# A change to a kernel

A Trainium2 kernel in raw Bass for eight cores. Each change is traced through the code before it is run; then its result is given, and at the end why.

## The inputs

From the reference program:

~~~python
kernel_name = 'mk_sandwich_d1_jaxref_4096_65b789'
def setup_inputs(seed: int = 0):
    np.random.seed(seed)
    _w = jnp.asarray
    def _L0_attn_setup():
        import jax, jax.numpy as jnp
        import numpy as np
        IN_FEATURES = 4096
        OUT_FEATURES = 4096
        WEIGHT_SPARSITY = 0.9
        key = jax.random.key(seed)
        kx, kw, km, kb = jax.random.split(key, 4)
        x = jax.random.normal(kx, (4, 2048, IN_FEATURES), dtype=jnp.float32)
        dense_w = jax.random.normal(kw, (OUT_FEATURES, IN_FEATURES), dtype=jnp.float32)
        mask = jax.random.uniform(km, (OUT_FEATURES, IN_FEATURES)) >= WEIGHT_SPARSITY
        weight = dense_w * mask.astype(jnp.float32)
        bias = jax.random.uniform(kb, (OUT_FEATURES,), dtype=jnp.float32)
        return {'x': x, 'weight': weight, 'bias': bias}
    _L0_attn_in = _L0_attn_setup()
    def _L0_ffn_setup():
        import jax, jax.numpy as jnp
        import numpy as np
        B, S, D, O, E, R = (2, 4096, 4096, 4096, 8, 16)
        TOP_K = 2
        SCALING = 32.0 / 16.0
        key = jax.random.key(seed)
        k = jax.random.split(key, 6)
        x = jax.random.normal(k[0], (B, S, D), dtype=jnp.float32)
        W_base = jax.random.normal(k[1], (O, D), dtype=jnp.float32) * 0.02
        b_base = jax.random.normal(k[2], (O,), dtype=jnp.float32) * 0.02
        W_router = jax.random.normal(k[3], (E, D), dtype=jnp.float32) * 0.01
        lora_A = jax.random.normal(k[4], (E, R, D), dtype=jnp.float32) * (1.0 / np.sqrt(D))
        lora_B = jax.random.normal(k[5], (E, O, R), dtype=jnp.float32) * 0.02
        return {'x': x, 'W_base': W_base, 'b_base': b_base, 'W_router': W_router, 'lora_A': lora_A, 'lora_B': lora_B}
    _L0_ffn_in = _L0_ffn_setup()
    _d = {
        "L0_attn_x": _L0_attn_in["x"],
        "L0_attn_weight": _L0_attn_in["weight"],
        "L0_attn_bias": _L0_attn_in["bias"],
        "L0_ffn_W_base": _L0_ffn_in["W_base"],
        "L0_ffn_b_base": _L0_ffn_in["b_base"],
        "L0_ffn_W_router": _L0_ffn_in["W_router"],
        "L0_ffn_lora_A": _L0_ffn_in["lora_A"],
        "L0_ffn_lora_B": _L0_ffn_in["lora_B"],
    }
    _x0 = _d["L0_attn_x"]
    _d["L0_attn_x"] = jax.random.normal(jax.random.fold_in(jax.random.key(seed), 1), (4, 4096, 4096), dtype=_x0.dtype)
    del _x0
    return _d
~~~

## The kernel

This version passes the check below. Parts that the changes do not touch are left out, as marked.

~~~python
import numpy as np
from contextlib import ExitStack
import concourse.bass as bass
import concourse.mybir as mybir
from concourse.bass_utils import run_bass_kernel_spmd
F32 = mybir.dt.float32
BF16 = mybir.dt.bfloat16
AF = mybir.ActivationFunctionType
ALU = mybir.AluOpType
AX = mybir.AxisListType
D = 4096
TOK = 2048
C = 512
KT = D // 128
OC = D // 128
G2 = 1024
NG = KT // 2
NCORES = 8
EPS = 1e-5
SCALING = 2.0
HPOS = 30
SKEW = 12
SCR_A = 16
SCR_F = 12
FOLD = True
HILO = True
PRE = True
HEAD = False
LAG = 2 if HEAD else 0
PA = 12
FIN_A = PA + 1
FIN_B = 2 * PA + 2
P2A = list(range(14, 22))
NW = 5
NX = 3
NZ = 2
NQ = 2
def build_steps():
    steps = []
    def stage(s, kind, order, pair, lora_pair):
        ls = 0
        for oc in order:
            if lora_pair is not None and ls == HPOS:
                steps.append((s, ls, "H", 0, lora_pair))
                ls += 1
            steps.append((s, ls, kind, oc, pair))
            ls += 1
    plain = list(range(OC))
    stage(0, "A", plain, (0, 1), None)
    stage(1, "A", plain[OC - SCR_A:] + plain[:OC - SCR_A], (2, 3), (0, 1))
    stage(2, "F", plain, (0, 1), (2, 3))
    ls = 0
    for oc in range(OC - SKEW):
        steps.append((3, ls, "F", oc, (2, 3)))
        ls += 1
    for c in (2, 3):
        for oc in range(OC - SKEW, OC):
            steps.append((3, ls, "F", oc, (c,)))
            ls += 1
    return steps
STEPS = build_steps()
NSTEP = len(STEPS)
def build_units():
    units = [[] for _ in STEPS]
    of, place, n = {}, {}, 0
    for i, (s, ls, kind, oc, chunks) in enumerate(STEPS):
        if kind == "H":
            continue
        pairs = [(c, oc) for c in chunks]
        if FOLD and i < 2:
            pairs = [(i, 0), (i, 1)]
        if FOLD and i in (2, 3):
            pairs = [(i - 2, 2), (i - 2, 3)]
        for c, o in pairs:
            k = place.get((kind, c), 0)
            place[(kind, c)] = k + 1
            units[i].append((n, c, o, k))
            of[(kind, c, k)] = n
            n += 1
    return units, of
UNITS, UNIT_OF = build_units()
POS = {(st[0], o): u[3] for st, us in zip(STEPS, UNITS) for u in us for o in (u[2],)}
UNITS_BY = [sum(len(u) for u in UNITS[:i + 1]) for i in range(NSTEP)]
H_BY = [sum(1 for st in STEPS[:i + 1] if st[2] == "H") for i in range(NSTEP)]
FIRST = 2 if FOLD else 0
BG = {0: (2, 3), 1: (0, 1), 2: (2, 3), 3: (0, 1)}
def build_nc():
    nc = bass.Bass("TRN2", target_bir_lowering=False)
    xd = nc.dram_tensor("xT", [4, 8, 128, 2048], F32, kind="ExternalInput").ap()
    wA = nc.dram_tensor("wA", [OC, 2, 128, 2048], F32, kind="ExternalInput").ap()
    wF = nc.dram_tensor("wF", [OC, 2, 128, 2176], F32, kind="ExternalInput").ap()
    aT = nc.dram_tensor("aT", [2, 128, 2176], F32, kind="ExternalInput").ap()
    bi = nc.dram_tensor("bi", [128, 64], F32, kind="ExternalInput").ap()
    idm = nc.dram_tensor("idm", [128, 128], F32, kind="ExternalInput").ap()
    outd = nc.dram_tensor("out", [4, NG, 128, G2], F32, kind="ExternalOutput").ap()
    yd = nc.dram_tensor("yd", [4, NG, 128, G2], F32, kind="Internal").ap()
    zd = nc.dram_tensor("zd", [2, 4, NG, 128, G2], BF16, kind="Internal").ap()
    wsA = nc.dram_tensor("wsA", [max(SCR_A, 1), 2, 128, 2048], BF16, kind="Internal").ap()
    wsF = nc.dram_tensor("wsF", [max(SCR_F, 1), 2, 128, 2176], BF16, kind="Internal").ap()
    with ExitStack() as _es:
        def sb(name, shape, dt):
            return _es.enter_context(nc.sbuf_tensor(name, shape, dt))
        def ps(name):
            return _es.enter_context(nc.psum_tensor(name, [128, C], F32))
        def sem(name):
            return _es.enter_context(nc.semaphore(name))
        def sems(name, n):
            return [sem(f"{name}{i}") for i in range(n)]
        U = [sb(f"U{c}_", [128, KT * C], BF16) for c in range(4)]
        W = [sb(f"w{i}_", [128, 2176], BF16) for i in range(NW)]
        zst = [[sb(f"zst{p}{i}_", [128, G2], BF16) for i in range(2)] for p in range(2)]
        sqe = [sb(f"sqe{i}_", [128, C], BF16) for i in range(4)]
        accS = [sb(f"accS{p}_", [128, C], F32) for p in range(2)]
        accQ = [sb(f"accQ{p}_", [128, C], F32) for p in range(2)]
        bgS = sb("bgS", [128, C], F32)
        bgQ = sb("bgQ", [128, C], F32)
        xr = [sb(f"xr{i}_", [128, G2], F32) for i in range(NX)]
        zr = [sb(f"zr{i}_", [128, G2], BF16) for i in range(NZ)]
        sqb = [sb(f"sqb{i}_", [128, G2], BF16) for i in range(NQ)]
# ... lines 120 to 137 left out
        P = [ps(f"P{i}_") for i in range(4)]
# ... lines 139 to 148 left out
        mm_unit = sem("mm_unit")
        z_ev = sem("z_ev")
        acc_ok = sem("acc_ok")
        z_out = [sems(f"z_out{p}_", 2) for p in range(2)]
        xr_in = sems("xr_in", NX)
        xr_out = sems("xr_out", NX)
        zr_in = sems("zr_in", NZ)
        y_ok = sem("y_ok")
        bg_a = sem("bg_a")
# ... lines 158 to 179 left out
        def col(t, k):
            return t[:, k * C:(k + 1) * C]
        def grp(t, g):
            return t[:, g * G2:(g + 1) * G2]
        def two(t):
            return t.rearrange("p (a c) -> p a c", c=C)
        def y_early(g):
            t = U[2 if g < NG // 2 else 0][:].bitcast(F32)
            return t[:, g % (NG // 2) * G2:(g % (NG // 2) + 1) * G2]
        def both(row):
            return row[:].unsqueeze(1).to_broadcast([128, 2, C])
        LN = {}
        for s, kind in ((-1, "x"), (0, "x"), (1, "z"), (1, "y"), (2, "z"), (2, "y"),
                        (3, "z")):
            pair = (0, 1) if s == -1 else BG[s]
            for c in pair:
                LN[(s, kind, c)] = len(LN)
        LN[(4, "z", 2)] = len(LN)
        LN[(4, "z", 3)] = len(LN)
        RING = {}
# ... lines 200 to 206 left out
        YN = dict(RING)
        for g in range(NG):
            YN.setdefault((4, 3, g), len(YN))
        SQ = {}
        for s, pair in ((-1, (0, 1)), (0, (2, 3)), (1, (0, 1)), (2, (2, 3))):
            for c in pair:
                for g in range(NG):
                    SQ[(s, c, g)] = len(SQ)
        def pass1(s, ls):
            a, b = BG[s]
            if 1 <= ls <= PA:
                return [(a, g) for g in range(NG * (ls - 1) // PA, NG * ls // PA)]
            if FIN_A < ls < FIN_B:
                q = ls - FIN_A
                return [(b, g) for g in range(NG * (q - 1) // PA, NG * q // PA)]
            return []
        def pass2(s, ls):
            a, b = BG[s]
            if ls in P2A:
                k = P2A.index(ls)
                return [(a, g) for g in range(NG * k // len(P2A), NG * (k + 1) // len(P2A))]
            if FIN_B <= ls < FIN_B + 4:
                return [(b, 4 * (ls - FIN_B) + g) for g in range(4)]
            return []
        END2 = OC
        def outs(ls):
            if 1 <= ls <= 8:
                return [(3, 0, 2 * (ls - 1)), (3, 0, 2 * ls - 1)]
            if 9 <= ls <= 16:
                return [(3, 1, 2 * (ls - 9)), (3, 1, 2 * ls - 17)]
            if SKEW and ls > END2:
                g = 2 * (ls - END2 - 1)
                return [(4, 2, g), (4, 2, g + 1)] if g < NG else []
            return []
        def early_in(ls):
            if END2 < ls <= END2 + NG // 2:
                return [ls - END2 - 1]
            if END2 + NG // 2 < ls:
                k = NG // 2 + 3 * (ls - END2 - NG // 2 - 1)
                return range(k, min(k + 3, NG))
            return []
        LEFT = []
        done = [r for ls in range(OC + SKEW) for r in outs(ls)]
        for c in (2, 3):
            for g in range(NG):
                if (4, c, g) not in done:
                    LEFT.append((4, c, g))
        def kept(i):
            s, ls, kind, oc, chunks = STEPS[i]
            return s == 0 and oc >= OC - SCR_A or kind == "F" and s == 2 and oc >= OC - SCR_F
        KEPT_BY = {}
        for i in range(NSTEP):
            for j in (2 * i, 2 * i + 1):
                KEPT_BY[j] = (KEPT_BY.get(j - NW, 0)) + kept(i)
        def tensor_program(t):
            def stats(s, kind, c):
                n = LN[(s, kind, c)]
                p = c % 2
                if n >= 2:
                    t.wait_ge(st_a, n - 1)
                    t.wait_ge(var_ok, n - 1)
                if HILO:
                    if kind == "y":
                        t.matmul(psM[p][:], onesf[32 * c:32 * c + 1, :],
                                 mxrow[32 * c:32 * c + 1, :], start=True, stop=True)
                    t.wait_ge(hl_ok, n - 1)
                    if kind != "y":
                        for j in range(2):
                            t.matmul(psM[p][:], onesb[:], col(sqb[0], j), start=(j == 0),
                                     stop=(j == 1))
                    for j in range(2):
                        m = t.matmul(psE[p][:], onesb[:], col(sqb[1], j), start=(j == 0),
                                     stop=(j == 1))
                    m.then_inc(st_pe, 1)
                elif kind == "y":
                    t.matmul(psM[p][:], onesf[32 * c:32 * c + 1, :], mxrow[32 * c:32 * c + 1, :],
                             start=True, stop=True)
                    t.wait_ge(bgq_ok, SQ[(s, c, NG - 1)] + 1 - 2 * NG)
                    t.matmul(psE[p][:], onesf[:], bgQ[:], start=True,
                             stop=True).then_inc(st_pe, 1)
                elif kind == "x":
                    t.wait_ge(bgq_ok, SQ[(s, c, NG - 1)] + 1 - 2 * NG)
                    t.matmul(psM[p][:], onesf[:], bgS[:], start=True, stop=True)
                    t.matmul(psE[p][:], onesf[:], bgQ[:], start=True,
                             stop=True).then_inc(st_pe, 1)
                else:
                    t.wait_ge(acc_ok, UNIT_OF[("A" if s == 1 or s == 2 and c > 1 else "F",
                                               c, OC - 1)] + 1)
                    t.matmul(psM[p][:], onesf[:], accS[p][:], start=True, stop=True)
                    t.matmul(psE[p][:], onesf[:], accQ[p][:], start=True,
                             stop=True).then_inc(st_pe, 1)
            def head_stats(c):
                p = c % 2
                for g in range(NG):
                    n = SQ[(-1, c, g)]
                    t.wait_ge(bg_a, n + 1)
                    for j in range(2):
                        k = 2 * g + j
                        t.matmul(psM[p][:], onesb[:], col(U[c], k),
                                 start=(k == 0), stop=(k == KT - 1))
                        m = t.matmul(psE[p][:], onesb[:], col(sqb[n % NQ], j),
                                     start=(k == 0), stop=(k == KT - 1))
                    m.then_inc(hd_pe, 1)
            def head_raw(c):
                p = c % 2
                for g in range(NG + LAG):
                    if g < NG:
                        if g % 2 == 0:
                            t.wait_ge(ux_in[c][g // 2], 16)
                        for k in (2 * g, 2 * g + 1):
                            for o in range(2):
# ... lines 318 to 325 left out
                                if k == KT - 1:
                                    m.then_inc(mm_unit, 1)
                    if g >= LAG:
                        n = SQ[(-1, c, g - LAG)]
                        t.wait_ge(bg_a, n + 1)
                        if HEAD and c == 0 and g - LAG == NG - 1:
                            t.wait_ge(hs_ok, 1)
                            t.matmul(psM[p][:], onesf[:], bgS[:], start=True, stop=True)
                        for j in range(2):
                            k = 2 * (g - LAG) + j
                            if not (HEAD and c == 0):
                                t.matmul(psM[p][:], onesb[:], col(U[c], k),
                                         start=(k == 0), stop=(k == KT - 1))
# ... lines 339 to 346 left out
                                             W[2 * o + k // 16][:, k % 16 * 128:
                                                                (k % 16 + 1) * 128],
                                             onesb[:, 0:1], start=(k == 0), stop=(k == KT - 1))
                        m.then_inc(ws_pe, 1)
            def half(i, kh, chunk_no):
                s, ls, kind, oc, chunks = STEPS[i]
                j = 2 * i + kh
                c = chunks[chunk_no]
                wt = W[j % NW]
                if kind == "H":
                    bank = psE[c % 2]
                else:
                    n = UNIT_OF[(kind, c, POS[(s, oc)])]
                    bank = P[n % 4]
                    if kh == 0 and n >= 4:
                        t.wait_ge(z_ev, n - 3)
                if chunk_no == 0 or i == FIRST:
                    t.wait_ge(w_in[j % NW], 16 * (j // NW + 1))
                for q in range(16):
                    k = 16 * kh + q
                    if i == FIRST and k % 2 == 0:
                        t.wait_ge(u_ok, NG * c + k // 2 + 1)
                    m = t.matmul(bank[:], wt[:, q * 128:(q + 1) * 128], col(U[c], k),
                                 start=(k == 0), stop=(k == KT - 1 and kind != "F"))
                last = chunk_no == len(chunks) - 1
                if kind == "H":
                    return
                if kh == 0:
                    if last:
                        m.then_inc(w_half, 1)
                elif kind == "A":
                    m.then_inc(mm_unit, 1)
                elif kind == "F":
                    t.matmul(bank[:], wt[:, 2048:2176], hp[c][:], start=False,
                             stop=True).then_inc(mm_unit, 1)
            def gated(c):
                for ii in (2, 3):
                    t.wait_ge(z_ev, UNIT_OF[("A", c, ii)] - 3)
                for kh in range(2):
                    for q in range(16):
                        k = 16 * kh + q
                        if k % 2 == 0:
                            t.wait_ge(u_ok, NG * c + k // 2 + 1)
                        for ii in (2, 3):
                            m = t.matmul(P[UNIT_OF[("A", c, ii)] % 4][:],
                                         W[(2 * ii + kh) % NW][:, q * 128:(q + 1) * 128],
                                         col(U[c], k), start=(k == 0), stop=(k == KT - 1))
                            if k == 15:
                                m.then_inc(w_half, 1)
                            if k == KT - 1:
                                m.then_inc(mm_unit, 1)
            def logits(i, c, last):
                for tt in range(4):
                    e = (c % 2) * 32 + tt * 8
                    for k in range(KT):
                        m = t.matmul(psM[0][:, e:e + 8],
                                     U[c][:, k * C + tt * 128:k * C + (tt + 1) * 128],
                                     W[(2 * i + k // 16) % NW][:, 2048 + k % 16 * 8:
                                                               2056 + k % 16 * 8],
                                     start=(k == 0), stop=(k == KT - 1))
                if last:
                    m.then_inc(h_mm, 1)
            def spread_weights(c, nth, tgt, last):
                for tt in range(4):
                    j = (c % 2) * 4 + tt
                    m = t.matmul(tgt[:, tt * 128:(tt + 1) * 128],
                                 sqb[0][:, j * 128:(j + 1) * 128], ident[:],
                                 start=True, stop=True)
                if last:
                    m.then_inc(wer_pe, 1)
# ... lines 417 to 420 left out
                head_raw(1)
            else:
                head_stats(0)
            for i in range(FIRST, NSTEP):
                s, ls, kind, oc, chunks = STEPS[i]
                if i == FIRST and not FOLD:
                    half(i, 0, 0)
                    half(i, 1, 0)
                    head_stats(1)
                    half(i, 0, 1)
                    half(i, 1, 1)
                    continue
                if FOLD and i in (2, 3):
                    if i == 2:
                        for ii in (2, 3):
                            half(ii, 0, 0)
                            half(ii, 1, 0)
                        gated(1)
                    continue
                if ls == 0 and s in (1, 2, 3):
                    if s == 1:
                        t.wait_ge(u_ok, 4 * NG)
                    else:
                        t.wait_ge(hp_ok, 2 * (s - 1))
                if kind == "H":
# ... lines 446 to 448 left out
                for kh in range(2):
                    for no in range(len(chunks)):
                        half(i, kh, no)
                    if kh == 0 and s < 3:
                        if ls == FIN_A:
                            stats(s, "x" if s == 0 else "y", BG[s][0])
                        if ls == FIN_B:
                            stats(s, "x" if s == 0 else "y", BG[s][1])
                    if kh == 0 and ls == 0 and s in (1, 2, 3):
                        stats(s, "z", BG[s][0])
                if ls == 0 and s in (1, 2, 3):
                    stats(s, "z", BG[s][1])
                if kind == "H":
                    logits(i, chunks[0], False)
                    logits(i, chunks[1], True)
                if s in (1, 2) and ls == HPOS + 1:
                    t.wait_ge(wx_ok, s)
                    spread_weights(BG[s][0], s, psM[1], False)
                    spread_weights(BG[s][1], s, psM[0], True)
                if SKEW and s == 3 and ls == END2:
                    stats(4, "z", 2)
            if not SKEW:
                stats(4, "z", 2)
            stats(4, "z", 3)
        def vector_program(v):
            count = [0]
            def held(inst):
                count[0] += 1
                inst.then_inc(v_self, 1)
            def settle():
                v.wait_ge(v_self, count[0])
            def accumulate(tgt, src, first):
                if first:
                    held(v.tensor_copy(tgt, src))
                else:
                    held(v.tensor_add(tgt, tgt, src))
            def unit_sums(n, c, oc, k, stage):
                p = c % 2
                z = col(U[c - 2], oc) if stage == 3 else col(zst[p][(k // 2) % 2], k % 2)
                v.wait_ge(z_ev, n + 1)
                settle()
                accumulate(accS[p][:], z, k == 0)
                if k == 0:
                    v.tensor_copy(accQ[p][:], sqe[n % 4][:]).then_inc(acc_ok, 1)
                else:
                    if n > 0:
                        v.wait_ge(acc_ok, n)
                    v.tensor_add(accQ[p][:], accQ[p][:], sqe[n % 4][:]).then_inc(acc_ok, 1)
            def split(s, kind, c):
                if not HILO:
                    return
                n = LN[(s, kind, c)]
                if n >= 3:
                    v.wait_ge(st_pe, n - 2)
                settle()
                sums = [(1, bgQ)] if kind == "y" else [(0, bgS), (1, bgQ)]
                if kind == "z":
                    sums = [(0, accS[c % 2]), (1, accQ[c % 2])]
                    v.wait_ge(acc_ok, UNIT_OF[("A" if s == 1 or s == 2 and c > 1 else "F",
                                               c, OC - 1)] + 1)
                else:
                    v.wait_ge(bgq_ok, SQ[(s, c, NG - 1)] + 1 - 2 * NG)
                for k, acc in sums:
                    held(v.tensor_copy(col(sqb[k], 0), acc[:]))
                settle()
                for k, acc in sums:
                    m = v.tensor_sub(col(sqb[k], 1), acc[:], col(sqb[k], 0))
                    if k == 1:
                        m.then_inc(hl_ok, 1)
                    else:
                        held(m)
            def variance(s, kind, c):
                n = LN[(s, kind, c)]
                v.wait_ge(st_a, n + 1)
                v.tensor_sub(var[:], psE[c % 2][:], var[:]).then_inc(var_ok, 1)
            def ring_y(s, c, g, from_ring):
                zt = zr[ZR[(s, c, g)] % NZ][:] if from_ring else grp(U[c - 2], g)
                if from_ring:
                    v.wait_ge(zr_in[ZR[(s, c, g)] % NZ], 16 * (ZR[(s, c, g)] // NZ + 1))
                held(v.tensor_sub(two(zt), two(zt), both(mb[c % 2])))
                settle()
                held(v.tensor_mul(two(zt), two(zt), both(ib[c % 2])))
                settle()
                if (s, c, g) in RING:
                    r = RING[(s, c, g)]
                    v.wait_ge(xr_in[r % NX], 16 * (r // NX + 1))
                    yt = xr[r % NX][:]
                else:
                    v.wait_ge(yp_in[g], 16)
                    yt = y_early(g)
                v.tensor_add(yt, yt, zt).then_inc(y_ok, 1)
            def square_sums(s, c, g, with_sum):
                n = SQ[(s, c, g)]
                v.wait_ge(bg_a, n + 1)
                for j in range(2):
                    settle()
# ... lines 545 to 553 left out
            def unfold(n, c, o):
                v.wait_ge(mm_unit, n + 1)
                v.wait_ge(ws_a, 1)
                held(v.scalar_tensor_tensor(P[n][:], mb[c][:], wsn[:, o:o + 1], P[n][:],
                                            ALU.mult, ALU.add))
                settle()
                v.tensor_mul(P[n][:], P[n][:], ib[c][:]).then_inc(fix_ok, 1)
            def normalise(c, g):
                held(v.tensor_sub(two(grp(U[c], g)), two(grp(U[c], g)), both(mb[c % 2])))
                settle()
                v.tensor_mul(two(grp(U[c], g)), two(grp(U[c], g)),
                             both(ib[c % 2])).then_inc(u_ok, 1)
            def route(s):
                def e8(t):
                    return t[:].rearrange("p (a e) -> p a e", e=8)
                def spread(t):
                    return t[:].unsqueeze(2).to_broadcast([128, 8, 8])
# ... lines 571 to 616 left out
            for i in range(NSTEP):
                s, ls, kind, oc, chunks = STEPS[i]
                if s in (1, 2, 3) and ls == 1:
                    variance(s, "z", BG[s][0])
                    variance(s, "z", BG[s][1])
                if i > 0:
                    for n, c, o, k in UNITS[i - 1]:
                        unit_sums(n, c, o, k, STEPS[i - 1][0])
                if s in (1, 2, 3) and ls == 0:
                    split(s, "z", BG[s][0])
                    split(s, "z", BG[s][1])
                if s < 3:
                    groups = pass1(s, ls)
                    for c, g in groups:
                        if s > 0:
                            if g == 0:
                                v.wait_ge(ib_ok, LN[(s, "z", c)] + 1)
                            ring_y(s, c, g, True)
                        if g > 0:
                            square_sums(s, c, g - 1, s == 0)
                    if groups and groups[-1][1] == NG - 1:
                        square_sums(s, groups[-1][0], NG - 1, s == 0)
                        split(s, "x" if s == 0 else "y", groups[-1][0])
                    kind2 = "x" if s == 0 else "y"
                    if ls == FIN_A:
                        variance(s, kind2, BG[s][0])
                        v.wait_ge(ib_ok, LN[(s, kind2, BG[s][0])] + 1)
                    if ls == FIN_B:
                        variance(s, kind2, BG[s][1])
                        v.wait_ge(ib_ok, LN[(s, kind2, BG[s][1])] + 1)
                    for c, g in pass2(s, ls):
                        normalise(c, g)
                    if s > 0 and ls == HPOS + 1:
                        route(s)
                    if s > 0 and ls == HPOS + 2:
                        for c in BG[s]:
                            v.wait_ge(wer_a, 2 * (s - 1) + c % 2 + 1)
                            v.tensor_mul(hp[c][:], psE[c % 2][:], hp[c][:]).then_inc(hp_ok, 1)
                else:
                    if SKEW and ls == END2:
                        split(4, "z", 2)
                    if SKEW and ls == END2 + 1:
                        variance(4, "z", 2)
                        v.wait_ge(ib_ok, LN[(4, "z", 2)] + 1)
                    for ss, c, g in outs(ls):
                        if g == 0 and ss == 3:
                            v.wait_ge(ib_ok, LN[(3, "z", c)] + 1)
                        ring_y(ss, c, g, ss == 3)
            for n, c, o, k in UNITS[NSTEP - 1]:
                unit_sums(n, c, o, k, 3)
            if not SKEW:
                split(4, "z", 2)
            split(4, "z", 3)
            for ss, c, g in LEFT:
                if g == 0:
                    variance(4, "z", c)
                    v.wait_ge(ib_ok, LN[(4, "z", c)] + 1)
                ring_y(ss, c, g, False)
        def scalar_program(a):
            def inverse(s, kind, c):
                n = LN[(s, kind, c)]
                p = c % 2
                if s == -1:
                    a.wait_ge(hd_pe, NG * (c + 1))
                else:
                    a.wait_ge(st_pe, n - 1)
                if n >= 1:
                    a.wait_ge(ib_ok, n)
                if kind == "x":
                    a.activation(mxrow[32 * c:32 * c + 1, :], psM[p][32 * c:32 * c + 1, :],
                                 AF.Copy, scale=float(D))
                if kind != "x" or s >= 0:
                    settle_bg(s, kind, c)
                a.copy(mb[p][:], psM[p][:])
                a.activation(var[:], psM[p][:], AF.Square).then_inc(st_a, 1)
                a.wait_ge(var_ok, n + 1)
                a.activation(var[:], var[:], AF.Ln, bias=epst[:]).then_inc(ln_ok, 1)
                a.wait_ge(ln_ok, n + 1)
                a.activation(ib[p][:], var[:], AF.Exp, scale=-0.5).then_inc(ib_ok, 1)
            def settle_bg(s, kind, c):
                if kind == "z":
                    if s < 4:
                        a.wait_ge(u_ok, 2 * NG * (s + 1))
                    else:
                        a.wait_ge(y_ok, 6 * NG)
                elif kind == "y":
                    a.wait_ge(y_ok, RING[(s, c, NG - 1)] + 1)
                else:
                    a.wait_ge(u_ok, 2 * NG)
            def evacuate(i):
                s = STEPS[i][0]
                kind = STEPS[i][2]
                for n, c, oc, k in UNITS[i]:
                    p = c % 2
                    if FOLD and i < 2:
                        a.wait_ge(fix_ok, n + 1)
                    else:
                        a.wait_ge(mm_unit, n + 1)
                    if n >= 4:
                        a.wait_ge(acc_ok, n - 3)
                    if s < 3:
                        pair = s * NG + k // 2
                        if k % 2 == 0 and pair >= 2:
                            a.wait_ge(z_out[p][pair % 2], 16 * (pair // 2))
                        z = col(zst[p][pair % 2], k % 2)
                    else:
                        z = col(U[c - 2], oc)
                    b = bis[:, (0 if kind == "A" else 32) + oc:
                            (0 if kind == "A" else 32) + oc + 1]
                    a.activation(z, P[n % 4][:], AF.Identity, bias=b)
                    a.activation(sqe[n % 4][:], P[n % 4][:], AF.Square,
                                 bias=b).then_inc(z_ev, 1)
            def square(s, c, g, src):
                n = SQ[(s, c, g)]
                if n >= NQ:
                    if s == -1:
                        a.wait_ge(hd_pe, n - NQ + 1)
                    elif n - NQ >= 2 * NG:
                        a.wait_ge(bgq_ok, n - NQ + 1 - 2 * NG)
                    else:
                        a.wait_ge(hd_pe, n - NQ + 1)
                a.activation(sqb[n % NQ][:], src, AF.Square).then_inc(bg_a, 1)
            a.wait_ge(b_in, 16)
            a.wait_ge(c_v, 3)
            for c in (0, 1):
                for g in range(NG):
# ... lines 743 to 749 left out
                    if FOLD and c == 1 and g == 10:
                        evacuate(0)
                inverse(-1, "x", c)
            if FOLD:
                evacuate(1)
            for i in range(NSTEP):
                s, ls, kind, oc, chunks = STEPS[i]
                if s in (1, 2, 3) and ls == 1:
                    inverse(s, "z", BG[s][0])
                    inverse(s, "z", BG[s][1])
                if s < 3:
                    for c, g in pass1(s, ls):
                        if s == 0:
                            if g % 2 == 0:
                                a.wait_ge(ux_in[c][g // 2], 16)
                            square(s, c, g, grp(U[c], g))
                        else:
                            r = RING[(s, c, g)]
                            a.wait_ge(y_ok, r + 1)
                            a.copy(grp(U[c], g), xr[r % NX][:])
                            square(s, c, g, xr[r % NX][:])
                    kind2 = "x" if s == 0 else "y"
                    if ls == FIN_A:
                        inverse(s, kind2, BG[s][0])
                    if ls == FIN_B:
                        inverse(s, kind2, BG[s][1])
                    if s > 0 and ls == HPOS + 1:
                        a.wait_ge(rt_v, 2 * s)
                        a.activation(e2[:], e2[:], AF.Exp).then_inc(rt_a, 1)
                        a.activation(el[:], el[:], AF.Exp).then_inc(rt_a, 1)
                    if s > 0 and ls == HPOS + 2:
                        a.wait_ge(wer_pe, s)
                        a.copy(hp[BG[s][0]][:], psM[1][:]).then_inc(wer_a, 1)
                        a.copy(hp[BG[s][1]][:], psM[0][:]).then_inc(wer_a, 1)
                elif SKEW and ls == END2 + 1:
                    inverse(4, "z", 2)
                if i >= FIRST:
                    evacuate(i)
            if not SKEW:
                inverse(4, "z", 2)
            inverse(4, "z", 3)
        def gpsimd_program(g):
            def weights(i, halves=(0, 1)):
                s, ls, kind, oc, chunks = STEPS[i]
                for kh in halves:
                    j = 2 * i + kh
                    o = j - NW
                    if o >= 0 and kept(o // 2):
                        g.wait_ge(w_kept[o % NW], 16 * KEPT_BY[o])
                    if o >= 0:
                        if STEPS[o // 2][2] == "H":
                            g.wait_ge(h_mm, H_BY[o // 2])
                        elif o % 2 == 0:
                            g.wait_ge(w_half, o // 2 + 1 - H_BY[o // 2])
                        elif FOLD and o in (1, 5):
                            g.wait_ge(mm_unit, o + 2)
                        else:
                            g.wait_ge(mm_unit, UNITS_BY[o // 2])
                    if kind == "H":
                        g.dma_start(W[j % NW][:], aT[kh]).then_inc(w_in[j % NW], 16)
                    elif s == 1 and oc >= OC - SCR_A:
                        g.dma_start(W[j % NW][:, 0:2048],
                                    wsA[oc - OC + SCR_A, kh]).then_inc(w_in[j % NW], 16)
                    elif s == 3 and oc >= OC - SCR_F:
                        g.dma_start(W[j % NW][:],
                                    wsF[oc - OC + SCR_F, kh]).then_inc(w_in[j % NW], 16)
                    elif kind == "A":
                        g.dma_start(W[j % NW][:, 0:2048],
                                    wA[oc, kh]).then_inc(w_in[j % NW], 16)
                    else:
                        g.dma_start(W[j % NW][:], wF[oc, kh]).then_inc(w_in[j % NW], 16)
            def x_load(c, b):
                g.dma_start(U[c][:, b * 2048:(b + 1) * 2048],
                            xd[c, b]).then_inc(ux_in[c][b], 16)
            for b in range(8):
                x_load(0, b)
                if b == 0:
                    g.dma_start(ident[:], idm).then_inc(id_in, 16)
                if FOLD and b in (0, 2):
                    weights(0, (b // 2,))
                    weights(1, (b // 2,))
            if not FOLD:
                weights(0)
            for b in range(8):
                x_load(1, b)
            first = max(FIRST, 1)
            for i in range(first, NSTEP):
                weights(i)
                if i < first + 16:
                    x_load(2 + (i - first) // 8, (i - first) % 8)
        def sync_program(y):
            def spill(i):
                s = STEPS[i][0]
                if s == 3:
                    return
                for n, c, oc, k in UNITS[i]:
                    if k % 2 == 1:
                        p = c % 2
                        pair = s * NG + k // 2
                        y.wait_ge(z_ev, n + 1)
                        y.dma_start(zd[s // 2, c, oc // 2],
                                    zst[p][pair % 2][:]).then_inc(z_out[p][pair % 2], 16)
            def keep(i):
                if i >= NSTEP or not kept(i):
                    return
                s, ls, kind, oc, chunks = STEPS[i]
                for kh in range(2):
                    j = 2 * i + kh
                    y.wait_ge(w_in[j % NW], 16 * (j // NW + 1))
                    if kind == "A":
                        y.dma_start(wsA[oc - OC + SCR_A, kh],
                                    W[j % NW][:, 0:2048]).then_inc(w_kept[j % NW], 16)
                    else:
                        y.dma_start(wsF[oc - OC + SCR_F, kh],
                                    W[j % NW][:]).then_inc(w_kept[j % NW], 16)
            def load(s, c, g):
                r = RING[(s, c, g)]
                if r >= NX:
                    y.wait_ge(xr_out[r % NX], 16 * (r // NX))
                src = xd[c, g // 2, :, (g % 2) * G2:(g % 2 + 1) * G2] if s < 3 else yd[c, g]
                y.dma_start(xr[r % NX][:], src).then_inc(xr_in[r % NX], 16)
                if s < 4:
                    z = ZR[(s, c, g)]
                    if z >= NZ:
                        y.wait_ge(y_ok, z - NZ + 1)
                    y.dma_start(zr[z % NZ][:],
                                zd[0 if s < 3 else 1, c, g]).then_inc(zr_in[z % NZ], 16)
            def early(g):
                if g < NG // 2:
                    y.wait_ge(mm_unit, UNIT_OF[("F", 2, OC - 1)] + 1)
                else:
                    y.wait_ge(y_ok, YN[(4, 2, NG - 1)] + 1)
                y.dma_start(y_early(g), yd[3, g]).then_inc(yp_in[g], 16)
            def store(s, c, g):
                y.wait_ge(y_ok, YN[(s, c, g)] + 1)
                if (s, c, g) not in RING:
                    y.dma_start(outd[c, g], y_early(g)).then_inc(o_out, 16)
                    return
                r = RING[(s, c, g)]
                if s < 3:
                    y.wait_ge(bg_a, SQ[(s, c, g)] + 1)
                tgt = yd[c, g] if s < 3 else outd[c, g]
                y.dma_start(tgt, xr[r % NX][:]).then_inc(xr_out[r % NX], 16)
            def ahead(s, c, g):
                if (s, c, g) not in RING:
                    return
                r = RING[(s, c, g)] + NX - 1
                if r < len(RING):
                    s2, c2, g2 = RING_AT[r]
                    if s2 == s or (s, s2) == (3, 4):
                        load(s2, c2, g2)
            y.dma_start(bis[:], bi).then_inc(b_in, 16)
            for i in range(NSTEP):
                s, ls, kind, oc, chunks = STEPS[i]
                if i > 0:
                    spill(i - 1)
                if s in (1, 2, 3) and ls == 0:
                    for p in range(2):
                        for k in range(2):
                            y.wait_ge(z_out[p][k], 16 * (NG // 2) * s)
                    if s == 3:
                        for k in range(NX):
                            y.wait_ge(xr_out[k], 16 * len(range(k, 4 * NG, NX)))
                    for g in range(NX - 1):
                        load(s, BG[s][0], g)
                if s in (1, 2):
                    for c, g in pass1(s, ls):
                        store(s, c, g)
                        ahead(s, c, g)
                elif s == 3:
                    for ss, c, g in outs(ls):
                        store(ss, c, g)
# ... lines 922 to 926 left out
            for ss, c, g in LEFT:
                if PRE and (c, g) == (3, 0):
                    for k in range(NG):
                        if all(k not in early_in(ls) for ls in range(OC + SKEW)):
                            early(k)
                store(ss, c, g)
                ahead(ss, c, g)
            if PRE:
                y.wait_ge(o_out, 16 * NG)
            for k in range(NX):
                y.wait_ge(xr_out[k], 16 * len(range(k, len(RING), NX)))
        ZR = {}
        RING_AT = list(RING)
# ... lines 940 to 949 left out
_NC_CACHE = None
def kernel(L0_attn_x, L0_attn_weight, L0_attn_bias, L0_ffn_W_base, L0_ffn_b_base,
# ... lines 952 to 954 left out
    W = np.asarray(L0_attn_weight, dtype=np.float32)
# ... lines 956 to 961 left out
    B, S, _ = x.shape
    T = B * S
    def tile_w(Wm):
        return Wm.reshape(OC, 128, 2, 16, 128).transpose(0, 2, 4, 3, 1).reshape(OC, 2, 128, 2048)
# ... lines 966 to 975 left out
    if _NC_CACHE is None:
        _NC_CACHE = build_nc()
# ... lines 978 to 981 left out
    for core in range(NCORES):
# ... lines 983 to 991 left out
~~~

## The check

Each version is built for the chip and then run in the instruction-level simulator with its race detector on. The run must end, and the outputs must be finite and agree with the reference within bounds. A version can fail by a data race, a semaphore race, a deadlock, NaN or inf, wrong values, a read of memory that it has not written, or a refusal by the build. The simulator fills memory that was never written with NaN and refuses most reads of bytes that still belong to an earlier tile.

## Change 1, to the kernel above

~~~diff
--- before.py
+++ after.py
@@ -23,9 +23,11 @@
 SCR_A = 16
 SCR_F = 12
 FOLD = True
+COPY_AT = (0, 6, 12, 13, 14, 15)
 HILO = True
+ASTORE = False
 PRE = True
-HEAD = False
+HEAD = True
 LAG = 2 if HEAD else 0
 PA = 12
 FIN_A = PA + 1
@@ -48,18 +50,23 @@
     plain = list(range(OC))
     stage(0, "A", plain, (0, 1), None)
     stage(1, "A", plain[OC - SCR_A:] + plain[:OC - SCR_A], (2, 3), (0, 1))
-    stage(2, "F", plain, (0, 1), (2, 3))
+    rest = iter(plain[:OC - SCR_F])
+    copied = iter(plain[OC - SCR_F:])
+    stage(2, "F", [next(copied if k // 2 in COPY_AT else rest) for k in plain],
+          (0, 1), (2, 3))
     ls = 0
     for oc in range(OC - SKEW):
         steps.append((3, ls, "F", oc, (2, 3)))
         ls += 1
-    for c in (2, 3):
-        for oc in range(OC - SKEW, OC):
-            steps.append((3, ls, "F", oc, (c,)))
+    for chunks, ocs in (((2,), range(OC - SKEW, OC - 2)), ((2, 3), (OC - 2, OC - 1)),
+                        ((3,), range(OC - SKEW, OC - 2))):
+        for oc in ocs:
+            steps.append((3, ls, "F", oc, chunks))
             ls += 1
     return steps
 STEPS = build_steps()
 NSTEP = len(STEPS)
+JOINT = NSTEP - (SKEW - 2) - 2
 def build_units():
     units = [[] for _ in STEPS]
     of, place, n = {}, {}, 0
@@ -71,6 +78,8 @@
             pairs = [(i, 0), (i, 1)]
         if FOLD and i in (2, 3):
             pairs = [(i - 2, 2), (i - 2, 3)]
+        if i in (JOINT, JOINT + 1):
+            pairs = [(2 + i - JOINT, OC - 2), (2 + i - JOINT, OC - 1)]
         for c, o in pairs:
             k = place.get((kind, c), 0)
             place[(kind, c)] = k + 1
@@ -79,7 +88,7 @@
             n += 1
     return units, of
 UNITS, UNIT_OF = build_units()
-POS = {(st[0], o): u[3] for st, us in zip(STEPS, UNITS) for u in us for o in (u[2],)}
+POS = {(st[0], u[1], u[2]): u[3] for st, us in zip(STEPS, UNITS) for u in us}
 UNITS_BY = [sum(len(u) for u in UNITS[:i + 1]) for i in range(NSTEP)]
 H_BY = [sum(1 for st in STEPS[:i + 1] if st[2] == "H") for i in range(NSTEP)]
 FIRST = 2 if FOLD else 0
@@ -228,22 +237,23 @@
             if FIN_B <= ls < FIN_B + 4:
                 return [(b, 4 * (ls - FIN_B) + g) for g in range(4)]
             return []
-        END2 = OC
+        END2 = STEPS[JOINT + 1][1]
         def outs(ls):
             if 1 <= ls <= 8:
                 return [(3, 0, 2 * (ls - 1)), (3, 0, 2 * ls - 1)]
             if 9 <= ls <= 16:
                 return [(3, 1, 2 * (ls - 9)), (3, 1, 2 * ls - 17)]
-            if SKEW and ls > END2:
-                g = 2 * (ls - END2 - 1)
+            if ls >= END2:
+                g = 2 * (ls - END2)
                 return [(4, 2, g), (4, 2, g + 1)] if g < NG else []
             return []
         def early_in(ls):
-            if END2 < ls <= END2 + NG // 2:
-                return [ls - END2 - 1]
-            if END2 + NG // 2 < ls:
-                k = NG // 2 + 3 * (ls - END2 - NG // 2 - 1)
-                return range(k, min(k + 3, NG))
+            if END2 + 5 <= ls <= END2 + 8:
+                k = 2 * (ls - END2 - 5)
+                return [k, k + 1]
+            if END2 + 8 < ls:
+                k = NG // 2 + 4 * (ls - END2 - 9)
+                return range(k, min(k + 4, NG))
             return []
         LEFT = []
         done = [r for ls in range(OC + SKEW) for r in outs(ls)]
@@ -356,7 +366,7 @@
                 if kind == "H":
                     bank = psE[c % 2]
                 else:
-                    n = UNIT_OF[(kind, c, POS[(s, oc)])]
+                    n = UNIT_OF[(kind, c, POS[(s, c, oc)])]
                     bank = P[n % 4]
                     if kh == 0 and n >= 4:
                         t.wait_ge(z_ev, n - 3)
@@ -430,6 +440,15 @@
                     half(i, 0, 1)
                     half(i, 1, 1)
                     continue
+                if i == JOINT:
+                    for no in range(2):
+                        for ii in (JOINT, JOINT + 1):
+                            half(ii, 0, no)
+                            half(ii, 1, no)
+                            if (no, ii) == (1, JOINT):
+                                stats(4, "z", 2)
+                if i in (JOINT, JOINT + 1):
+                    continue
                 if FOLD and i in (2, 3):
                     if i == 2:
                         for ii in (2, 3):
@@ -465,10 +484,6 @@
                     t.wait_ge(wx_ok, s)
                     spread_weights(BG[s][0], s, psM[1], False)
                     spread_weights(BG[s][1], s, psM[0], True)
-                if SKEW and s == 3 and ls == END2:
-                    stats(4, "z", 2)
-            if not SKEW:
-                stats(4, "z", 2)
             stats(4, "z", 3)
         def vector_program(v):
             count = [0]
@@ -653,9 +668,8 @@
                             v.wait_ge(wer_a, 2 * (s - 1) + c % 2 + 1)
                             v.tensor_mul(hp[c][:], psE[c % 2][:], hp[c][:]).then_inc(hp_ok, 1)
                 else:
-                    if SKEW and ls == END2:
+                    if ls == END2:
                         split(4, "z", 2)
-                    if SKEW and ls == END2 + 1:
                         variance(4, "z", 2)
                         v.wait_ge(ib_ok, LN[(4, "z", 2)] + 1)
                     for ss, c, g in outs(ls):
@@ -664,8 +678,6 @@
                         ring_y(ss, c, g, ss == 3)
             for n, c, o, k in UNITS[NSTEP - 1]:
                 unit_sums(n, c, o, k, 3)
-            if not SKEW:
-                split(4, "z", 2)
             split(4, "z", 3)
             for ss, c, g in LEFT:
                 if g == 0:
@@ -726,6 +738,10 @@
                     a.activation(z, P[n % 4][:], AF.Identity, bias=b)
                     a.activation(sqe[n % 4][:], P[n % 4][:], AF.Square,
                                  bias=b).then_inc(z_ev, 1)
+                    if ASTORE and s < 3 and k % 2 == 1:
+                        a.wait_ge(z_ev, n + 1)
+                        a.dma_start(zd[s // 2, c, oc // 2],
+                                    zst[p][pair % 2][:]).then_inc(z_out[p][pair % 2], 16)
             def square(s, c, g, src):
                 n = SQ[(s, c, g)]
                 if n >= NQ:
@@ -768,6 +784,9 @@
                             a.wait_ge(y_ok, r + 1)
                             a.copy(grp(U[c], g), xr[r % NX][:])
                             square(s, c, g, xr[r % NX][:])
+                            if ASTORE:
+                                a.wait_ge(bg_a, SQ[(s, c, g)] + 1)
+                                a.dma_start(yd[c, g], xr[r % NX][:]).then_inc(xr_out[r % NX], 16)
                     kind2 = "x" if s == 0 else "y"
                     if ls == FIN_A:
                         inverse(s, kind2, BG[s][0])
@@ -781,12 +800,10 @@
                         a.wait_ge(wer_pe, s)
                         a.copy(hp[BG[s][0]][:], psM[1][:]).then_inc(wer_a, 1)
                         a.copy(hp[BG[s][1]][:], psM[0][:]).then_inc(wer_a, 1)
-                elif SKEW and ls == END2 + 1:
+                elif s == 3 and ls == END2:
                     inverse(4, "z", 2)
                 if i >= FIRST:
                     evacuate(i)
-            if not SKEW:
-                inverse(4, "z", 2)
             inverse(4, "z", 3)
         def gpsimd_program(g):
             def weights(i, halves=(0, 1)):
@@ -803,6 +820,8 @@
                             g.wait_ge(w_half, o // 2 + 1 - H_BY[o // 2])
                         elif FOLD and o in (1, 5):
                             g.wait_ge(mm_unit, o + 2)
+                        elif o == 2 * JOINT + 1:
+                            g.wait_ge(mm_unit, UNITS_BY[JOINT] + 1)
                         else:
                             g.wait_ge(mm_unit, UNITS_BY[o // 2])
                     if kind == "H":
@@ -840,7 +859,7 @@
         def sync_program(y):
             def spill(i):
                 s = STEPS[i][0]
-                if s == 3:
+                if s == 3 or ASTORE:
                     return
                 for n, c, oc, k in UNITS[i]:
                     if k % 2 == 1:
@@ -881,6 +900,8 @@
                     y.wait_ge(y_ok, YN[(4, 2, NG - 1)] + 1)
                 y.dma_start(y_early(g), yd[3, g]).then_inc(yp_in[g], 16)
             def store(s, c, g):
+                if ASTORE and s < 3:
+                    return
                 y.wait_ge(y_ok, YN[(s, c, g)] + 1)
                 if (s, c, g) not in RING:
                     y.dma_start(outd[c, g], y_early(g)).then_inc(o_out, 16)
~~~

### Trace

1. The hunks, in order.
 - Constants: `COPY_AT` and `ASTORE = False` are new, and `HEAD = True` makes `LAG` 2.
 - `build_steps`: stage 2's `oc` order is permuted. Stage 3's tail becomes chunk 2 on oc 20..29, both chunks on 30 and 31, then chunk 3 on 20..29. `JOINT` is new.
 - `build_units`: the two joint steps get units by chunk. `POS` is keyed by (s, c, oc).
 - `END2`, `outs`, `early_in`: new stage 3 timetable.
 - `half`: `POS` lookup. Tensor loop: joint block, with `stats(4, "z", 2)` moved into it.
 - Vector and scalar: `split`, `variance` and `inverse` of (4, z, 2) sit at `ls == END2`; the `not SKEW` branches go.
 - `ASTORE` branches in scalar and sync.
 - gpsimd: a release wait for `o == 2 * JOINT + 1`.

2. Numbers. Stages take 32, 33, 33 and 42 steps, so `NSTEP` is 140 and `JOINT` is 140 - 10 - 2 = 128. Stage 3 starts at step 98, so step 128 is ls 30 with oc 30, and step 129 is ls 31 with oc 31. `END2` is 31. Units before step 128: 128 for A, 64 for stage 2, 40 + 10 for stage 3, total 242. Units 242, 243 are (2,30), (2,31) with k 30, 31; units 244, 245 are (3,30), (3,31) with k 20, 21; 246..255 are chunk 3, oc 20..29, with k 22..31. So `UNIT_OF[("F", 2, 31)]` is 243 and the chunk 3 entry is 255, both truly last of their chunk.

3. Does the tensor queue produce units in that order? The block runs `no` 0 over steps 128 and 129, then `no` 1. That is 242, 243, 244, then `stats`, then 245. `mm_unit` counts match. Banks are 2, 3, 0, 1, each accumulation finished before the next starts, behind `t.wait_ge(z_ev, n - 3)`. Matching order closes this.

4. Can a W slot be reloaded while chunk 3 still needs it? The four halves are j 256..259, slots 1, 2, 3, 4. j 260 takes slot 0 after step 127. j 261 has o 256 and waits `w_half` 128 + 1 - 2 = 127; only `half(128, 0, 1)` increments, because `last` is false for chunk_no 0. j 262 has o 257 and waits `UNITS_BY[128] + 1` = 245, which is unit 244, the last reader of slot 2. j 263 waits `w_half` 128, given by `half(129, 0, 1)`. j 264 waits 246. Each release follows the last reader, and no joint load depends on a joint matmul.

5. Does `stats(4, "z", 2)` in mid-block deadlock? Its n is 14, so it waits `hl_ok` 13, from the vector `split` at step 129. Before that, vector runs `unit_sums` for 242 and 243, needing `z_ev` 244. Scalar's `evacuate(128)` gives that from `mm_unit` 244, already issued by the tensor queue. Then `split` needs `acc_ok` 244, which is met. Scalar at step 129 waits `st_pe` 13, `ib_ok` 14 and `y_ok` 96; the stage 1, 2 and 3 outputs total 32 + 32 + 32 by ls 16. Vector's `variance` follows at `st_a` 15. Unit 244 needs only `z_ev` 241 and unit 245 needs 242, so tensor never waits for `evacuate(129)` there. No cycle.

6. Are `sqb`, `psM[0]` and `psE[0]` free then? `split` waits `st_pe` 12, which covers n 13. `stats` waits `st_a` 13 and `var_ok` 13, covering n 12, the previous user of p 0. The final `stats(4, "z", 3)` has `split` wait `st_pe` 13 before rewriting `sqb`. The p 0 banks and `sqb` are free.

7. Output timetable: `outs(31..38)` gives g 0..15 of (4,2). The z data in `U[0]` is complete at `z_ev` 244. `early_in` gives 0..7 at ls 36..39 and 8..11, 12..15 at 40 and 41; later ls give empty ranges. For g below 8, `early` overwrites `U[2]` after `mm_unit` 244, the last chunk 2 matmul. For g from 8 it overwrites `U[0]` after the last (4,2) `y_ok`. Chunk 3's z lies in `U[1]`. The sync loop lines that call `early` are left out; its own waits are printed and suffice.

8. Does the permuted stage 2 break pairing or copies? k 0, 1, 12, 13 and 24..31 are twelve positions taking oc 20..31; the other twenty take 0..19, so neither iterator runs dry. Pairs stay even/odd at even positions, so `zst` halves match `zd[..., oc // 2]`. Bias and LoRA columns go by `oc`.

9. Copies: the `wsF` row is `oc - 20` for write and read. Every kept slot's reload waits `w_kept` to `16 * KEPT_BY[o]`; the last kept step, 97, is reloaded at j 199 and 200, long before the first `wsF` read at ls 20 of stage 3. The Trainium skill's DMA page states that ordering comes from the full completion increment, and this wait supplies it.

10. Could the earlier copies at ls 0, 1, 12, 13 hang sync? The call to `keep` is left out. Stores at those steps wait `y_ok` and `bg_a`, fed by vector and scalar work that needs tensor only up to the previous step plus stats; slots being copied block only weights two or more steps on. At ls 0 the `z_out` waits are met by spills through step 64. No cycle appears at either placement.

11. `HEAD = True`. For chunk 0, `psM[0]` comes from one `onesf` × `bgS` matmul after `hs_ok` 1; the lines that build `bgS` and raise `hs_ok` are left out. The scale agrees with the printed `onesf` × `mxrow` use. Later rewriting of `bgS` needs `bg_a` 33, which scalar reaches only after `inverse(-1, "x", 0)`, hence `hd_pe` 16.

12. `LAG` 2: scalar's square n waits `hd_pe` n - 1, and tensor at trip g serves square g - 2, behind that trip's raw matmuls. Eighteen trips serve g 0..15. No cycle. The weight column sums loop over k in lines partly left out; no conflict is visible in what is printed.

13. `ASTORE` is false, so its DMA branches emit nothing. The `not SKEW` branches were dead with `SKEW` 12.

14. Weighing: no fault found. The riskiest new access is the reload of slots 1 to 4 under the joint steps, closed by `g.wait_ge(mm_unit, UNITS_BY[JOINT] + 1)` and the `last` test on `w_half`. Remaining doubt lies in the unseen `HEAD` lines. The forecast is a pass.

Verdict before the run: it passes the check (chance of passing: 83 in 100).

### Result

The version passed the check. It also gave the right result on a Trainium2 chip.

## Why change 1 passed

A near version failed with a data race:

~~~text
PsumBankConflict: PSUM bank conflict (core 0): PE WRITE(P0_) and the earlier Activation READ(P0_) both use PSUM bank 0, partitions 0-31, and nothing orders them: the earlier instruction is Activation instruction #743 and engine PE is only synchronized with Activation instructions through #741.
Prior Instruction I-14976 : ACT Activation out=[dt.bfloat16@sqe0__set:[[512, 128], [1, 512]]] in=[dt.float32@P0__set:[[512, 128], [1, 512]], dt.float32@bis_set+60:[[64, 128], [1, 1]], 1, 0] func=ActivationFunctionType.Square  update:S[z_ev]++1
[cut]
~~~

From that version to this one:

~~~diff
--- before.py
+++ after.py
@@ -89,5 +89,5 @@
     return units, of
 UNITS, UNIT_OF = build_units()
-POS = {(st[0], o): u[3] for st, us in zip(STEPS, UNITS) for u in us for o in (u[2],)}
+POS = {(st[0], u[1], u[2]): u[3] for st, us in zip(STEPS, UNITS) for u in us}
 UNITS_BY = [sum(len(u) for u in UNITS[:i + 1]) for i in range(NSTEP)]
 H_BY = [sum(1 for st in STEPS[:i + 1] if st[2] == "H") for i in range(NSTEP)]
@@ -367,5 +367,5 @@
                     bank = psE[c % 2]
                 else:
-                    n = UNIT_OF[(kind, c, POS[(s, oc)])]
+                    n = UNIT_OF[(kind, c, POS[(s, c, oc)])]
                     bank = P[n % 4]
                     if kh == 0 and n >= 4:
~~~

`POS` must give a unit's place per chunk. In stage 3's tail the chunks differ: chunk 2 runs oc 20..31 at k 20..31, while chunk 3 has oc 30, 31 at k 20, 21 and oc 20..29 at k 22..31. The key `(st[0], u[1], u[2])`, looked up as `POS[(s, c, oc)]`, keeps each matmul's bank and `t.wait_ge(z_ev, n - 3)` on the unit that `evacuate` reads.

The near version keyed by `(s, oc)`, so chunk 3's later entry overwrote chunk 2's. Chunk 2, oc 29 then looked up k 31, unit 243, and waited for `z_ev` 240. Chunk 2, oc 30 looked up k 20, unit 232: bank `P[0]`, and a wait for only 229, already met. The message fits. Its reader writes `sqe0` with bias column 60 = 32 + 28, which is oc 28 of chunk 2, unit 240, in `P0_`. Its square raises `z_ev` to 241. PE was synchronised through #741, the square before that unit's two activations, hence 240. The message names no matmul; oc 30 is the likely writer.

With the new key that matmul is unit 242, bank 2, behind `z_ev` 239. The rule, from the message and the Trainium skill's PSUM page, is that two engines' accesses to one bank and quadrant must be ordered.

The trace in hindsight. The pass was forecast, but the line that most needed closing was not tested. Step 1 lists the new `POS` key; no later step compares it with the old one. Step 2 computes the facts that make it necessary (chunk 2 at k 30, 31, chunk 3 at k 20, 21), and step 3's "Banks are 2, 3, 0, 1" holds only because of that key. Step 14 names the weight reload as riskiest instead.

Steps 10 to 12 rest partly on left-out lines (`keep`'s call, `hs_ok` and `bgS`, the weight sums). The simulator pass settles those doubts for the checker, and the right result on the chip was seen in the reported run.

To carry over. When a schedule change gives two chunks different orders over the same indices, check that every table mapping an index to a unit, bank or semaphore count is keyed by chunk too.
